# A change to a kernel

A Trainium2 kernel in Tile for eight cores. Each change is traced through the code before it is run; then its result is given, and at the end why.

## The inputs

From the reference program:

~~~python
kernel_name = 'mk_sandwich_d1_jaxref_r8_a1e629'
~~~

The reference program's inputs, by name, type and shape, before any split over the cores:

~~~text
L0_attn_x: bfloat16 [4, 256, 256]
L0_attn_Wq: bfloat16 [256, 256]
L0_attn_Wk: bfloat16 [256, 256]
L0_attn_Wv: bfloat16 [256, 256]
L0_attn_Wo: bfloat16 [256, 256]
L0_ffn_ln1_w: bfloat16 [256]
L0_ffn_ln2_w: bfloat16 [256]
L0_ffn_Wq: bfloat16 [256, 4096]
L0_ffn_Wk: bfloat16 [256, 512]
L0_ffn_Wv: bfloat16 [256, 512]
L0_ffn_Wo: bfloat16 [4096, 256]
L0_ffn_Wr: bfloat16 [256, 32]
L0_ffn_expert_bias: bfloat16 [32]
L0_ffn_Wg: bfloat16 [32, 256, 128]
L0_ffn_Wu: bfloat16 [32, 256, 128]
L0_ffn_Wd: bfloat16 [32, 128, 256]
L0_ffn_Wsg: bfloat16 [256, 128]
L0_ffn_Wsu: bfloat16 [256, 128]
L0_ffn_Wsd: bfloat16 [128, 256]
~~~

## The kernel

This version passes the check below. Parts that the changes do not touch are left out, as marked.

~~~python
import math
import numpy as np
import concourse.bass as bass
from concourse import mybir
F32 = mybir.dt.float32
F16 = mybir.dt.float16
BF = mybir.dt.bfloat16
I32 = mybir.dt.int32
AF = mybir.ActivationFunctionType
ALU = mybir.AluOpType
AX = mybir.AxisListType
PE = mybir.EngineType.PE
EPS = 1e-5
SHIFTB = 32.0
CAPA, CAPB = 10.0, 115.0
BIG = 1e4
SCA = 0.25
SCB = 1.0 / math.sqrt(128.0)
NEG = 1e30
def input_shard_spec():
    return {"L0_attn_x": (("core_a", "core_b"), None, None)}
def _tables():
    i = np.arange(128)
    tok = np.stack([2 * i, 2 * i + 1])
    keys = np.arange(256)
# ... lines 26 to 39 left out
    ka, kb = keys[:128], keys[128:]
    ma = (ka[:, None, None] <= qa[None]).astype(np.float64).reshape(128, 128)
    mb = (kb[:, None, None] <= qb[None]).astype(np.float64).reshape(128, 128)
    cen = np.eye(256) - 1.0 / 256
    cen = cen.reshape(2, 128, 256).transpose(1, 0, 2).reshape(128, 512)
    seen = np.stack([ma, np.ones_like(ma), mb], axis=1).reshape(128, 384) > 0
    first = np.concatenate([np.where(seen, CAPA / SCA, -BIG), cen, np.where(seen, CAPB / SCB, -BIG)], axis=1).astype(np.float16)
    return first, np.concatenate(rope, axis=1).astype(np.float16)
def kernel(tc, ins, outs):
    nc = tc.nc
    V, S, G, T = nc.vector, nc.scalar, nc.gpsimd, nc.tensor
    out = outs[0]
    first_np, rope_np = _tables()
    first_d = nc.inline_tensor(first_np, "tabfirst")
    rope_d = nc.inline_tensor(rope_np, "tabrope")
    r = V.partition_id() % 2
    S.preload_act_table_set("natural_log_exp_and_others")
    with (
        tc.sbuf_pool(name="w", bufs=1) as W,
        tc.sbuf_pool(name="tmp", bufs=2) as TMP,
        tc.manual_schedule(engines={PE}),
    ):
        cache = {}
        def tl(name, shape, dt, tag=None):
            if name not in cache:
                kw = {"tag": tag} if tag else {}
                cache[name] = W.tile(shape, dt, name=name, **kw)
            return cache[name]
        x = tl("x", [128, 2, 256], BF)
        nc.sync.dma_start(out=x[:].rearrange("p t d -> p (t d)"), in_=ins["L0_attn_x"][0].rearrange("(i t) d -> i (t d)", t=2))
        wa = {}
        for n, eng in (("Wq", nc.scalar), ("Wk", nc.sync), ("Wv", nc.scalar), ("Wo", nc.sync)):
            wa[n] = tl("a" + n, [128, 2, 256], BF)
            eng.dma_start(out=wa[n][:], in_=ins["L0_attn_" + n].rearrange("(c p) i -> p c i", p=128))
        first = tl("first", [128, 1280], F16)
        nc.sync.dma_start(out=first[:], in_=first_d[:, :])
        limitA = first[:, 0:384].rearrange("p (a q) -> p a q", a=3)
        limitB = first[:, 896:1280].rearrange("p (a q) -> p a q", a=3)
        center = first[:, 384:896].rearrange("p (c n) -> p c n", c=2)
        wk = tl("wk", [128, 2, 512], BF)
        wks = tl("wks", [128, 2, 512], BF)
        wv = tl("wv", [128, 2, 512], BF)
# ... lines 82 to 113 left out
        identb = tl("identb", [128, 128], BF)
        ident = tl("ident", [128, 128], F16)
        ones = tl("ones", [128, 128], BF)
        cst = tl("cst", [128, 8], F32)
        G.memset(identb[:], 1.0)
        G.affine_select(out=identb[:], in_=identb[:], pattern=[[1, 128]], base=0, channel_multiplier=-1, compare_op=ALU.is_equal, fill=0.0)
        G.memset(cst[:, 0:1], EPS)
        G.memset(cst[:, 1:2], -SHIFTB)
        G.memset(cst[:, 2:3], -0.5)
        G.memset(cst[:, 3:4], EPS * EPS)
        G.memset(cst[:, 4:5], 1e-30)
        G.tensor_copy(out=ident[:], in_=identb[:])
        eps_c, shift_c, half_c, eps2_c, tiny_c = (cst[:, i : i + 1] for i in range(5))
        wT = {}
        for n in ("Wq", "Wk"):
            wT[n] = tl("T" + n, [128, 2, 16, 32], BF)
            G.memset(wT[n][:], 0.0)
        wop = tl("wop", [128, 2, 16, 32], BF)
        G.memset(wop[:], 0.0)
        VA = tl("VA", [128, 2, 16, 32], F16)
        G.memset(VA[:], 0.0)
        G.memset(ones[:], 1.0)
        G.tensor_copy(out=wop[:, :, :, 0:16], in_=wa["Wo"][:].rearrange("p o (h d) -> p o h d", d=16))
        ln1 = tl("ln1", [128, 2], BF)
        ln2 = tl("ln2", [128, 2], BF)
        ebias = tl("ebias", [128, 32], BF)
        wr = tl("wr", [128, 2, 32], BF)
        G.dma_start(out=ln1[:], in_=ins["L0_ffn_ln1_w"].rearrange("(c p) -> p c", p=128), allow_slow_non_contiguous=True)
        G.dma_start(out=ln2[:], in_=ins["L0_ffn_ln2_w"].rearrange("(p c) -> p c", c=2))
        G.dma_start(out=ebias[:], in_=ins["L0_ffn_expert_bias"][:].partition_broadcast(128))
        G.dma_start(out=wr[:], in_=ins["L0_ffn_Wr"].rearrange("(p c) n -> p c n", c=2))
# ... lines 145 to 151 left out
        G.tensor_copy(out=ln1f[:], in_=ln1[:])
        G.tensor_copy(out=ln2f[:], in_=ln2[:])
        G.tensor_copy(out=ebf[:], in_=ebias[:])
        cos_o = tl("cos_o", [128, 128], F16)
        sin_o = tl("sin_o", [128, 128], F16)
        limit_o = tl("limit_o", [128, 3, 64], F16)
        def own_tables():
            for dst, src in ((cos_o, cosq), (sin_o, sinq)):
                V.tensor_copy(out=dst[:].rearrange("p (o n) -> p o n", o=1), in_=src.rearrange("p (t n) -> p t n", t=2)[:, bass.ds(r, 1), :])
            V.tensor_copy(out=limit_o[:].rearrange("p a (o n) -> p a o n", o=1), in_=limitB.rearrange("p a (t n) -> p a t n", t=2)[:, :, bass.ds(r, 1), :])
        acc = tl("acc", [128, 10], F32)
        rB = tl("rB", [128, 32], F32)
        def rsqrt(dst, src, n, bias=eps_c, scale=1.0):
            lnv = TMP.tile([128, 2], F32, name="lnv")
            S.activation(lnv[:, 0:n], src, AF.Ln, bias=bias, scale=scale)
            S.activation(dst, lnv[:, 0:n], AF.Exp, scale=-0.5)
        def stats(src, mv):
            st = TMP.tile([128, 6], F32, name="bnst")
            V.bn_stats(out=st[:], in_=src)
            V.bn_aggr(out=mv, in_=st[:])
        def attention(safe, PS, PO):
            def bank():
                return PO.tile([128, 512], F32, name="o", tag="o")
            def warm(n):
                ps = bank()
                for _ in range(n):
                    T.matmul(ps[:], wz[:, 0:128], wz[:], start=True, stop=True)
            def transposes(src, dst, evac):
                pt = PO.tile([128, 2, 256], F32, name="pt", tag="o")
                for c in range(2):
                    for t in range(2):
                        T.matmul(pt[:, c, :].rearrange("p (i t) -> p t i", t=2)[:, t], src[:, t, c * 128 : c * 128 + 128], ident[:], start=True, stop=True)
                    evac(c, dst[:, c, :], pt[:, c, :])
            if not safe:
                warm(4)
                for n in ("Wq", "Wk", "Wv"):
                    pt = PO.tile([128, 2, 2, 128], BF, name="ptw", tag="o")
                    for ic in range(2):
                        for oc in range(2):
                            T.transpose(pt[:, ic, oc, :], wa[n][:, oc, ic * 128 : ic * 128 + 128], identb[:])
                    if n == "Wv":
                        wT[n] = tl("T" + n, [128, 2, 256], BF)
                        S.copy(out=wT[n][:], in_=pt[:].rearrange("p i o q -> p i (o q)"))
                    else:
                        S.copy(out=wT[n][:, :, :, 0:16], in_=pt[:].rearrange("p i o (h d) -> p i (o h) d", d=16))
            mv = tl("mv0", [128, 2, 2], F32)
            rs = tl("rs0", [128, 2], F32)
            for t in range(2):
                stats(x[:, t, :], mv[:, t, :])
            rsqrt(rs[:], mv[:, :, 1], 2)
            h = tl("h", [128, 2, 256], F16)
            for t in range(2):
                V.tensor_scalar(h[:, t, :], x[:, t, :], mv[:, t, 0:1], rs[:, t : t + 1], ALU.subtract, ALU.mult)
            hT = tl("hT", [128, 2, 256], F16)
            transposes(h, hT, lambda c, o, i: (V.tensor_copy if c else S.copy)(out=o, in_=i))
            QK = tl("QK", [128, 4, 2, 256], F16)
            def qk(c):
                ps = bank()
                for i, n in enumerate(("Wq", "Wk")):
                    for ic in range(2):
                        rhs = hT[:, ic, :].rearrange("p (s f t) -> p s t f", s=2, t=2) if i == 0 else hT[:, ic, :]
                        T.matmul(ps[:, i * 256 : i * 256 + 256], wT[n][:, ic, 4 * c : 4 * c + 4, :].rearrange("p h d -> p (h d)"), rhs, start=ic == 0, stop=ic == 1)
                dst = QK[:, c].rearrange("p a q -> p (a q)")
                S.copy(out=dst, in_=ps[:])
            for c in range(4):
                qk(c)
            pv = bank()
            for k in range(2):
                for ic in range(2):
                    T.matmul(pv[:, k * 256 : k * 256 + 256], hT[:, ic, k * 128 : k * 128 + 128], wT["Wv"][:, ic, :], start=ic == 0, stop=ic == 1)
            V.tensor_copy(out=VA[:, :, :, 0:16], in_=pv[:].rearrange("p (k h d) -> p k h d", k=2, d=16))
            PA = tl("big", [128, 6144], F16)[:].rearrange("p (h q) -> p h q", h=16)
            if safe:
                bT = tl("bT", [128, 256], BF)
                V.tensor_scalar(bT[:].rearrange("p (a q) -> p a q", a=2), limitA[:, 0:3:2, :], 0.0, -NEG, ALU.is_lt, ALU.mult)
                bQ = tl("bQ", [128, 2, 128], BF)
                pt = PO.tile([128, 2, 128], BF, name="ptb", tag="o")
                for s in range(2):
                    T.transpose(pt[:, s, :], bT[:, s * 128 : s * 128 + 128], identb[:])
                V.tensor_copy(out=bQ[:], in_=pt[:])
                nmx = tl("nmx", [128, 4], F32)
                nmb = tl("nmb", [128, 4], BF)
                dg = tl("dg", [128, 4, 128], BF)
            def neg_max(ps, col):
                V.tensor_reduce(nmx[:, col : col + 1], ps, axis=AX.X, op=ALU.max, negate=True)
                V.tensor_copy(out=nmb[:, col : col + 1], in_=nmx[:, col : col + 1])
                V.tensor_scalar(nmx[:, col : col + 1], nmb[:, col : col + 1], 1.0, None, ALU.mult)
                V.tensor_scalar(dg[:, col, :], identb[:], nmx[:, col : col + 1], None, ALU.mult)
            def scoresA(hp):
                c, j0 = hp // 2, 2 * (hp % 2)
                ps = PS.tile([128, 2, 512], F32, name="s", tag="s")
                for i in range(2):
                    rows = slice(32 * (j0 + i), 32 * (j0 + i) + 16)
                    q, k = QK[rows, c, 0, :], QK[rows, c, 1, :]
                    if safe:
                        for s in range(2):
                            pm = bank()
                            T.matmul(pm[:, 0 : 128 * (s + 1)], q[:, s * 128 : s * 128 + 128], k[:, 0 : 128 * (s + 1)], start=True, stop=False, skip_group_check=True)
                            T.matmul(pm[:, s * 128 : s * 128 + 128], identb[:], bQ[:, s, :], start=False, stop=True, skip_group_check=True)
                            neg_max(pm[:, 0 : 128 * (s + 1)], 2 * i + s)
                    T.matmul(ps[:, i, 0:256], k[:, 0:128], q, start=True, stop=not safe, skip_group_check=True)
                    T.matmul(ps[:, i, 256:384], k[:, 128:256], q[:, 128:256], start=not safe, stop=not safe, skip_group_check=True)
                    if safe:
                        for s in range(2):
                            T.matmul(ps[:, i, s * 128 : s * 128 + 128], ones[:], dg[:, 2 * i + s, :], start=False, stop=False, skip_group_check=True)
                        T.matmul(ps[:, i, 256:384], ones[:], dg[:, 2 * i + 1, :], start=False, stop=False, skip_group_check=True)
                        T.matmul(ps[:, i, 0:128], identb[:], bT[:, 0:128], start=False, stop=False, skip_group_check=True)
                        T.matmul(ps[:, i, 256:384], identb[:], bT[:, 128:256], start=False, stop=True, skip_group_check=True)
                pa = PA[:, 2 * hp : 2 * hp + 2, :]
                if safe:
                    S.activation(pa, ps[:, :, 0:384], AF.Exp, scale=SCA)
                else:
                    sc = TMP.tile([128, 2, 384], F32, name="scA", tag="f0")
                    V.tensor_tensor(out=sc[:], in0=ps[:, :, 0:384], in1=first[:, 0:384].unsqueeze(1).to_broadcast([128, 2, 384]), op=ALU.min)
                    S.activation(pa, sc[:], AF.Exp, scale=SCA, accum_out=acc[:, 2 + hp : 3 + hp])
            oA, sA = [], []
            def avA(c):
                if c % 2 == 0:
                    oA.append(bank())
                    sA.append(bank())
                for dst, ls in ((oA[-1], VA), (sA[-1], None)):
                    o = dst[:, (c % 2) * 256 : (c % 2) * 256 + 256]
                    for k in range(2):
                        for j in range(4):
                            hd = 4 * c + j
                            lhs = ones[:, 0:32] if ls is None else VA[:, k, hd, :]
                            rows = slice(32 * j, 32 * j + 32)
                            if k == 0:
                                T.matmul(o[rows, :], lhs, PA[:, hd, 0:256], start=True, stop=False, skip_group_check=True)
                            else:
                                T.matmul(o[rows, 128:256], lhs, PA[:, hd, 256:384], start=False, stop=True, skip_group_check=True)
            OAT = tl("OAT", [128, 4, 256], F16)
            def normA(half):
                ln = TMP.tile([128, 512], F32, name="lnS", tag="f0")
                rb = TMP.tile([128, 512], F32, name="rb", tag="f1")
                S.activation(ln[:], sA[half][:], AF.Ln, bias=tiny_c)
                S.activation(rb[:], ln[:], AF.Exp, scale=-1.0, accum_out=acc[:, half : half + 1])
                for i in range(2):
                    V.tensor_tensor(
                        out=OAT[:, 2 * half + i, :].rearrange("p (t s f) -> p s t f", t=2, s=2),
                        in0=oA[half][:, i * 256 : i * 256 + 256].rearrange("p (s t f) -> p s t f", t=2, s=2),
                        in1=rb[:, i * 256 : i * 256 + 256].rearrange("p (s t f) -> p s t f", t=2, s=2),
                        op=ALU.mult,
                    )
            scoresA(0)
            scoresA(1)
            if not safe:
                wT["Wo"] = tl("TWo", [128, 4, 256], F16)
                for c2 in range(2):
                    pw = bank()
                    for i in range(2):
                        c = 2 * c2 + i
                        for oc in range(2):
                            T.matmul(pw[:, i * 256 : i * 256 + 256], wop[:, oc, 4 * c : 4 * c + 4, :].rearrange("p h d -> p (h d)"), center[:, oc, :], start=oc == 0, stop=oc == 1)
                    V.tensor_copy(out=wT["Wo"][:, 2 * c2 : 2 * c2 + 2, :].rearrange("p c n -> p (c n)"), in_=pw[:])
            scoresA(2)
            scoresA(3)
            avA(0)
            scoresA(4)
            scoresA(5)
            avA(1)
            normA(0)
            scoresA(6)
            scoresA(7)
            avA(2)
            avA(3)
            normA(1)
            wo_ps = [bank(), bank()]
            for c2 in range(2):
                for t in range(2):
                    for c in (2 * c2, 2 * c2 + 1):
# ... lines 323 to 343 left out
            def evac_ln1(c, o, i):
                if c:
                    V.tensor_scalar(o, i, ln1f[:, c : c + 1], None, ALU.mult)
                else:
                    S.activation(o, i, AF.Copy, scale=ln1f[:, c : c + 1])
# ... lines 349 to 359 left out
            KR = tl("KR", [128, 4, 2, 256], F16)
            VB = tl("VB", [128, 2, 4, 129], F16)
            if not safe:
                G.memset(VB[:, :, :, 128:129], 1.0)
            def keys(kv):
                ps = bank()
                for a, w in enumerate((wk, wks)):
                    for ic in range(2):
                        T.matmul(ps[:, a * 256 : a * 256 + 256], w[:, ic, kv * 128 : kv * 128 + 128], hbT[:, ic, :], start=ic == 0, stop=ic == 1)
                k16 = TMP.tile([128, 512], F16, name="k16", tag="t0")
                S.copy(out=k16[:], in_=ps[:])
                for a in range(2):
                    eng = G if (a == 1 and kv >= 2) else V
                    m0 = TMP.tile([128, 512], F16, name=f"m{a}", tag=f"t{1 + a}")
                    eng.tensor_tensor(out=m0[:], in0=k16[:], in1=ktab[:, a, :], op=ALU.mult)
                    eng.tensor_tensor(out=KR[:, kv, a, :], in0=m0[:, 0:256], in1=m0[:, 256:512], op=ALU.add)
            def values(k):
                ps = bank()
                for ic in range(2):
                    T.matmul(ps[:], hbT[:, ic, k * 128 : k * 128 + 128], wv[:, ic, :], start=ic == 0, stop=ic == 1)
                S.copy(out=VB[:, k, :, 0:128], in_=ps[:].rearrange("p (v d) -> p v d", v=4))
            QC = tl("big", [128, 6144], F16)[:, 0:4096].rearrange("p (g q) -> p g q", g=8)
            QS = tl("QS", [128, 8, 512], F16)
            def queries(g):
                ps = bank()
                for i in range(4):
                    hd = 4 * g + i
                    for ic in range(2):
                        T.matmul(ps[:, i * 128 : i * 128 + 128], wq[:, ic, hd * 128 : hd * 128 + 128], hbo[:, ic, :], start=ic == 0, stop=ic == 1)
                q16 = TMP.tile([128, 512], F16, name="q16", tag="f1")
                S.copy(out=q16[:], in_=ps[:])
                for dst, tab in ((QC, cos_o), (QS, sin_o)):
                    V.tensor_tensor(
                        out=dst[:, g, :].rearrange("p (h q) -> p h q", h=4),
                        in0=q16[:].rearrange("p (h q) -> p h q", h=4),
                        in1=tab[:].unsqueeze(1).to_broadcast([128, 4, 128]),
                        op=ALU.mult,
                    )
            if safe:
# ... lines 399 to 406 left out
                pt = PO.tile([128, 2, 128], BF, name="ptb", tag="o")
# ... lines 408 to 410 left out
            OB = {}
            OBT = tl("OBT", [128, 32, 128], F16)
            st = {}
            def scoresB(g):
                kv = g // 2
                ps = PS.tile([128, 1024], F32, name="s", tag="s")
                qc, qs = QC[:, g, :], QS[:, g, :]
                half = lambda q: q.rearrange("p (h q) -> p h q", h=4)[:, :, 64:128]
                sa, sb = ps[:, 0:512], ps[:, 512:768]
                if safe:
                    for i in range(4):
                        pm = bank()
                        for a, q in enumerate((qc, qs)):
                            T.matmul(pm[:, 0:256], q[:, i * 128 : i * 128 + 128], KR[:, kv, a, :], start=a == 0, stop=False, skip_group_check=True)
                        T.matmul(pm[:, 0:256], identb[:], bQo[:].rearrange("p a k -> p (a k)"), start=False, stop=True, skip_group_check=True)
                        neg_max(pm[:, 0:256], i)
                T.matmul(sa, KR[:, kv, 0, 0:128], qc, start=True, stop=False, skip_group_check=True)
                T.matmul(sa, KR[:, kv, 1, 0:128], qs, start=False, stop=not safe, skip_group_check=True)
                T.matmul(sb, KR[:, kv, 0, 128:256], half(qc), start=True, stop=False, skip_group_check=True)
                T.matmul(sb, KR[:, kv, 1, 128:256], half(qs), start=False, stop=not safe, skip_group_check=True)
                if safe:
                    T.matmul(sa, ones[:], dg[:].rearrange("p h q -> p (h q)"), start=False, stop=False, skip_group_check=True)
                    T.matmul(sb, ones[:], dg[:, :, 64:128], start=False, stop=False, skip_group_check=True)
                    T.matmul(sa.rearrange("p (h q) -> p h q", h=4)[:, :, 0:64], identb[:], bTo[:, 0, :].unsqueeze(1).to_broadcast([128, 4, 64]), start=False, stop=True, skip_group_check=True)
                    T.matmul(sb, identb[:], bTo[:, 1, :].unsqueeze(1).to_broadcast([128, 4, 64]), start=False, stop=True, skip_group_check=True)
                p = TMP.tile([128, 768], BF, name="pB")
                if safe:
                    S.activation(p[:], ps[:, 0:768], AF.Exp, scale=SCB)
                else:
                    sc = TMP.tile([128, 768], F32, name="sc", tag="f0")
                    V.tensor_tensor(out=sc[:, 0:512].rearrange("p (h s q) -> p h s q", h=4, s=2), in0=sa.rearrange("p (h s q) -> p h s q", h=4, s=2), in1=limit_o[:, 0:2, :].unsqueeze(1).to_broadcast([128, 4, 2, 64]), op=ALU.min)
                    V.tensor_tensor(out=sc[:, 512:768].rearrange("p (h q) -> p h q", h=4), in0=sb.rearrange("p (h q) -> p h q", h=4), in1=limit_o[:, 2, :].unsqueeze(1).to_broadcast([128, 4, 64]), op=ALU.min)
                    S.activation(p[:], sc[:], AF.Exp, scale=SCB, bias=shift_c)
                st[g] = (ps, p)
            def avB(g):
                kv = g // 2
                ps, p = st.pop(g)
                po = bank()
                o3 = po[:, 0:387].rearrange("p (h d) -> p h d", h=3)
                o1 = ps[:, 768:897]
                for i in range(4):
                    o = o3[:, i, :] if i < 3 else o1
                    T.matmul(o, p[:, i * 128 : i * 128 + 128], VB[:, 0, kv, :], start=True, stop=False, skip_group_check=True)
                    T.matmul(o[64:128], p[:, 512 + i * 64 : 576 + i * 64], VB[:, 1, kv, :], start=False, stop=True, skip_group_check=True)
                su = TMP.tile([128, 4], F32, name="su")
                V.tensor_scalar(su[:, 0:3], o3[:, :, 128], 1e-37, None, ALU.max)
                V.tensor_scalar(su[:, 3:4], o1[:, 128:129], 1e-37, None, ALU.max)
                V.reciprocal(rB[:, 4 * g : 4 * g + 4], su[:])
                OB[g] = ob = TMP.tile([128, 4, 128], F16, name="ob")
                V.tensor_tensor(out=ob[:, 0:3, :], in0=o3[:, :, 0:128], in1=rB[:, 4 * g : 4 * g + 3].unsqueeze(2).to_broadcast([128, 3, 128]), op=ALU.mult)
                V.tensor_scalar(ob[:, 3, :], o1[:, 0:128], rB[:, 4 * g + 3 : 4 * g + 4], None, ALU.mult)
            def transB(g):
                pt = PO.tile([128, 512], F16, name="ptB", tag="o")
                for i in range(4):
                    T.transpose(pt[:, i * 128 : i * 128 + 128], OB[g][:, i, :], ident[:])
                S.copy(out=OBT[:, 4 * g : 4 * g + 4, :].rearrange("p h q -> p (h q)"), in_=pt[:])
            pw = PO.tile([128, 256], F32, name="pw", bufs=1)
            def proj(g):
                for hd in range(4 * g, 4 * g + 4):
                    T.matmul(pw[:], OBT[:, hd, :], wo[:, hd, :], start=hd == 0, stop=hd == 31)
            keys(0)
            queries(0)
            keys(1)
            queries(1)
            values(0)
            values(1)
            scoresB(0)
            for g in range(8):
                if g + 2 < 8:
                    queries(g + 2)
                if g < 2:
                    keys(2 + g)
                if g + 1 < 8:
                    scoresB(g + 1)
                avB(g)
                if g >= 1:
                    transB(g - 1)
                if g >= 2:
                    proj(g - 2)
            proj(6)
            if not safe:
                warm(2)
            transB(7)
            proj(7)
            x2 = tl("x2", [128, 256], F32)
            V.tensor_tensor(out=x2[:], in0=pw[:], in1=hso[:], op=ALU.add)
        def moe(safe, PG, PB, PY, check):
# ... lines 498 to 505 left out
            pt = PB.tile([128, 2, 128], F16, name="ptt", tag="b")
            for c in range(2):
                V.tensor_scalar(tt[:, c * 128 : c * 128 + 128], x2[:].rearrange("p (m c) -> p c m", c=2)[:, c, :], rt[:], None, ALU.mult)
                T.transpose(pt[:, c, :], tt[:, c * 128 : c * 128 + 128], ident[:])
                if c:
                    V.tensor_scalar(tT[:, c, :], pt[:, c, :], ln2f[:, c : c + 1], None, ALU.mult)
                else:
                    S.activation(tT[:, c, :], pt[:, c, :], AF.Copy, scale=ln2f[:, c : c + 1])
            pz = PB.tile([128, 32], F32, name="pz", tag="b")
            for c in range(2):
                T.matmul(pz[:], tT[:, c, :], wr[:, c, :], start=c == 0, stop=c == 1)
            units = [None] + list(range(8))
            gus, acts = {}, {}
            def gate_up(u):
                n = 1 if u is None else 4
                ps = PG.tile([128, 2, 512], F32, name="g", tag="g")
                for gu in range(2):
                    for i in range(n):
                        for c in range(2):
                            if u is None:
                                lhs = (wsg, wsu)[gu][:, c, :]
                            else:
                                e = 4 * u + i
                                lhs = (wg, wu)[gu][e // 8][:, e % 8, c, :]
                            T.matmul(ps[:, gu, i * 128 : i * 128 + 128], lhs, tT[:, c, :], start=c == 0, stop=c == 1)
                gus[u] = ps
            gate_up(None)
            gate_up(0)
            gate_up(1)
            sg = tl("sg", [128, 32], F32)
            S.activation(sg[:], pz[:], AF.Exp, scale=-1.0)
            V.tensor_scalar(sg[:], sg[:], 1.0, None, ALU.add)
            rr = tl("rr", [128, 32], F32)
            V.reciprocal(rr[:], sg[:])
# ... lines 540 to 550 left out
            py = PY.tile([128, 256], F32, name="py")
            wnT = tl("wnT", [32, 128], F16)
            WB = tl("big", [128, 6144], F16)[:, 0:4096].rearrange("p (g q) -> p g q", g=8)
            ptw = PB.tile([32, 128], F16, name="ptw2", tag="b")
            T.transpose(ptw[:], wn[:], ident[:])
            V.tensor_copy(out=wnT[:], in_=ptw[:])
            def bcast(u):
                pb = PB.tile([128, 512], F32, name="pb", tag="b")
                for i in range(4):
                    T.matmul(pb[:, i * 128 : i * 128 + 128], ident[0:32, 4 * u + i : 4 * u + i + 1].to_broadcast([32, 128]), wnT[:], start=True, stop=True)
                S.copy(out=WB[:, u, :], in_=pb[:])
            def activate(u):
                n = 1 if u is None else 4
                ps = gus.pop(u)
                sl = TMP.tile([128, 512], F16, name="sl", tag="t0")
                act = TMP.tile([128, 512], BF, name="act", tag="t1")
                S.activation(sl[:, 0 : n * 128], ps[:, 0, 0 : n * 128], AF.Silu)
                if u is None:
                    V.tensor_tensor(out=act[:, 0:128], in0=ps[:, 1, 0:128], in1=sl[:, 0:128], op=ALU.mult)
                else:
                    sw = TMP.tile([128, 512], F16, name="sw", tag="t2")
                    V.tensor_tensor(out=sw[:], in0=sl[:], in1=WB[:, u, :], op=ALU.mult)
                    V.tensor_tensor(out=act[:], in0=ps[:, 1, :], in1=sw[:], op=ALU.mult)
                acts[u] = act
            def down(u):
                act = acts.pop(u)
                for i in range(1 if u is None else 4):
                    rhs = wsd[:] if u is None else wd[(4 * u + i) // 8][:, (4 * u + i) % 8, :]
                    T.matmul(py[:], act[:, i * 128 : i * 128 + 128], rhs, start=u is None, stop=u == 7 and i == 3)
            activate(None)
            bcast(0)
            activate(0)
            bcast(1)
            activate(1)
            for k in range(2, 8):
                gate_up(k)
                bcast(k)
                down(units[k - 2])
                activate(k)
            S.preload_act_table_set("natural_log_exp_and_others")
            found = check(PB) if check else None
            down(5)
            down(6)
            down(7)
            y = tl("y", [128, 256], F32)
            V.tensor_tensor(out=y[:], in0=py[:], in1=x2[:], op=ALU.add)
            return found
        def layer(safe, check=None):
            with tc.psum_pool(name="ps", bufs=2) as PS, tc.psum_pool(name="po", bufs=3) as PO:
                attention(safe, PS, PO)
            with tc.psum_pool(name="pg", bufs=3) as PG, tc.psum_pool(name="pb", bufs=1) as PB, tc.psum_pool(name="py", bufs=1) as PY:
                return moe(safe, PG, PB, PY, check)
        onef = tl("onef", [128, 1], F32)
        G.memset(onef[:], 1.0)
        def in_range(PB):
            ok = tl("ok", [128, 6], F32)
            okr = tl("okr", [128, 32], F32)
            oki = tl("oki", [1, 1], I32)
            V.tensor_reduce(ok[:, 4:5], acc[:, 2:10], axis=AX.X, op=ALU.add)
            V.tensor_scalar(ok[:, 4:5], ok[:, 4:5], math.exp(CAPA - 0.5), None, ALU.is_lt)
            V.tensor_scalar(okr[:], rB[:], math.exp(SHIFTB - CAPB + 1), None, ALU.is_gt)
            V.scalar_tensor_tensor(okr[:], rB[:], 1e34, okr[:], ALU.is_lt, ALU.mult, accum_out=ok[:, 0:1])
            V.tensor_reduce(ok[:, 1:2], acc[:, 0:2], axis=AX.X, op=ALU.add)
            V.scalar_tensor_tensor(ok[:, 3:4], ok[:, 1:2], 100.0, ok[:, 4:5], ALU.is_lt, ALU.mult)
            V.scalar_tensor_tensor(ok[:, 3:4], ok[:, 0:1], 32.0, ok[:, 3:4], ALU.is_ge, ALU.mult)
            pk = PB.tile([1, 1], F32, name="pk", tag="b")
# ... lines 617 to 622 left out
        ry = tl("ry", [128, 1], F32)
        def finish():
            y = cache["y"]
            stats(y[:], mvy[:])
            rsqrt(ry[:], mvy[:, 1:2], 1)
            V.tensor_scalar(y[:], y[:], mvy[:, 0:1], ry[:], ALU.subtract, ALU.mult)
            V.tensor_tensor(out=mine[:], in0=y[:], in1=cache["x1o"][:], op=ALU.add)
        oki = layer(False, in_range)
        good = nc.values_load(oki[0:1, 0:1])
# ... lines 632 to 642 left out
~~~

## The check

Each version is built for the chip and then run in the instruction-level simulator with its race detector on. The run must end, and the outputs must be finite and agree with the reference within bounds. A version can fail by a data race, a semaphore race, a deadlock, NaN or inf, wrong values, a read of memory that it has not written, or a refusal by the build. The simulator fills memory that was never written with NaN and refuses most reads of bytes that still belong to an earlier tile. Tile gives a tile its slot at its first write; tiles of one tag take their slots in the order in which the code first writes them, while other ready work may be reordered; a deadlock over slots is found when the kernel is built.

## Change 1, to the kernel above

~~~diff
--- before.py
+++ after.py
@@ -9,10 +9,12 @@
 AF = mybir.ActivationFunctionType
 ALU = mybir.AluOpType
 AX = mybir.AxisListType
-PE = mybir.EngineType.PE
+PE, ACT, DVE = mybir.EngineType.PE, mybir.EngineType.Activation, mybir.EngineType.DVE
 EPS = 1e-5
 SHIFTB = 32.0
-CAPA, CAPB = 10.0, 115.0
+CAPB = 115.0
+CLIP = 3.75
+LNS = 2.0**-28
 BIG = 1e4
 SCA = 0.25
 SCB = 1.0 / math.sqrt(128.0)
@@ -43,7 +45,7 @@
     cen = np.eye(256) - 1.0 / 256
     cen = cen.reshape(2, 128, 256).transpose(1, 0, 2).reshape(128, 512)
     seen = np.stack([ma, np.ones_like(ma), mb], axis=1).reshape(128, 384) > 0
-    first = np.concatenate([np.where(seen, CAPA / SCA, -BIG), cen, np.where(seen, CAPB / SCB, -BIG)], axis=1).astype(np.float16)
+    first = np.concatenate([ma, mb, cen, np.where(seen, CAPB / SCB, -BIG)], axis=1).astype(np.float16)
     return first, np.concatenate(rope, axis=1).astype(np.float16)
 def kernel(tc, ins, outs):
     nc = tc.nc
@@ -53,12 +55,12 @@
     first_d = nc.inline_tensor(first_np, "tabfirst")
     rope_d = nc.inline_tensor(rope_np, "tabrope")
     r = V.partition_id() % 2
-    S.preload_act_table_set("natural_log_exp_and_others")
     with (
         tc.sbuf_pool(name="w", bufs=1) as W,
         tc.sbuf_pool(name="tmp", bufs=2) as TMP,
-        tc.manual_schedule(engines={PE}),
+        tc.manual_schedule(engines={PE, ACT, DVE}),
     ):
+        S.preload_act_table_set("natural_log_exp_and_others")
         cache = {}
         def tl(name, shape, dt, tag=None):
             if name not in cache:
@@ -71,11 +73,11 @@
         for n, eng in (("Wq", nc.scalar), ("Wk", nc.sync), ("Wv", nc.scalar), ("Wo", nc.sync)):
             wa[n] = tl("a" + n, [128, 2, 256], BF)
             eng.dma_start(out=wa[n][:], in_=ins["L0_attn_" + n].rearrange("(c p) i -> p c i", p=128))
-        first = tl("first", [128, 1280], F16)
+        first = tl("first", [128, 1152], F16)
         nc.sync.dma_start(out=first[:], in_=first_d[:, :])
-        limitA = first[:, 0:384].rearrange("p (a q) -> p a q", a=3)
-        limitB = first[:, 896:1280].rearrange("p (a q) -> p a q", a=3)
-        center = first[:, 384:896].rearrange("p (c n) -> p c n", c=2)
+        maskA = first[:, 0:256]
+        limitB = first[:, 768:1152].rearrange("p (a q) -> p a q", a=3)
+        center = first[:, 256:768].rearrange("p (c n) -> p c n", c=2)
         wk = tl("wk", [128, 2, 512], BF)
         wks = tl("wks", [128, 2, 512], BF)
         wv = tl("wv", [128, 2, 512], BF)
@@ -117,23 +119,20 @@
         cst = tl("cst", [128, 8], F32)
         G.memset(identb[:], 1.0)
         G.affine_select(out=identb[:], in_=identb[:], pattern=[[1, 128]], base=0, channel_multiplier=-1, compare_op=ALU.is_equal, fill=0.0)
-        G.memset(cst[:, 0:1], EPS)
-        G.memset(cst[:, 1:2], -SHIFTB)
-        G.memset(cst[:, 2:3], -0.5)
-        G.memset(cst[:, 3:4], EPS * EPS)
-        G.memset(cst[:, 4:5], 1e-30)
         G.tensor_copy(out=ident[:], in_=identb[:])
-        eps_c, shift_c, half_c, eps2_c, tiny_c = (cst[:, i : i + 1] for i in range(5))
+        for i, v in enumerate((EPS, -SHIFTB, math.log(LNS), EPS * EPS, 1e-30)):
+            G.memset(cst[:, i : i + 1], v)
+        eps_c, shift_c, lns_c, eps2_c, tiny_c = (cst[:, i : i + 1] for i in range(5))
         wT = {}
         for n in ("Wq", "Wk"):
             wT[n] = tl("T" + n, [128, 2, 16, 32], BF)
             G.memset(wT[n][:], 0.0)
         wop = tl("wop", [128, 2, 16, 32], BF)
+        VA = tl("VA", [128, 2, 16, 32], F16)
         G.memset(wop[:], 0.0)
-        VA = tl("VA", [128, 2, 16, 32], F16)
+        G.tensor_copy(out=wop[:, :, :, 0:16], in_=wa["Wo"][:].rearrange("p o (h d) -> p o h d", d=16))
         G.memset(VA[:], 0.0)
         G.memset(ones[:], 1.0)
-        G.tensor_copy(out=wop[:, :, :, 0:16], in_=wa["Wo"][:].rearrange("p o (h d) -> p o h d", d=16))
         ln1 = tl("ln1", [128, 2], BF)
         ln2 = tl("ln2", [128, 2], BF)
         ebias = tl("ebias", [128, 32], BF)
@@ -159,7 +158,7 @@
             for dst, src in ((cos_o, cosq), (sin_o, sinq)):
                 V.tensor_copy(out=dst[:].rearrange("p (o n) -> p o n", o=1), in_=src.rearrange("p (t n) -> p t n", t=2)[:, bass.ds(r, 1), :])
             V.tensor_copy(out=limit_o[:].rearrange("p a (o n) -> p a o n", o=1), in_=limitB.rearrange("p a (t n) -> p a t n", t=2)[:, :, bass.ds(r, 1), :])
-        acc = tl("acc", [128, 10], F32)
+        acc = tl("acc", [128, 6], F32)
         rB = tl("rB", [128, 32], F32)
         def rsqrt(dst, src, n, bias=eps_c, scale=1.0):
             lnv = TMP.tile([128, 2], F32, name="lnv")
@@ -182,28 +181,32 @@
                     for t in range(2):
                         T.matmul(pt[:, c, :].rearrange("p (i t) -> p t i", t=2)[:, t], src[:, t, c * 128 : c * 128 + 128], ident[:], start=True, stop=True)
                     evac(c, dst[:, c, :], pt[:, c, :])
-            if not safe:
-                warm(4)
-                for n in ("Wq", "Wk", "Wv"):
-                    pt = PO.tile([128, 2, 2, 128], BF, name="ptw", tag="o")
-                    for ic in range(2):
-                        for oc in range(2):
-                            T.transpose(pt[:, ic, oc, :], wa[n][:, oc, ic * 128 : ic * 128 + 128], identb[:])
-                    if n == "Wv":
-                        wT[n] = tl("T" + n, [128, 2, 256], BF)
-                        S.copy(out=wT[n][:], in_=pt[:].rearrange("p i o q -> p i (o q)"))
-                    else:
-                        S.copy(out=wT[n][:, :, :, 0:16], in_=pt[:].rearrange("p i o (h d) -> p i (o h) d", d=16))
+            def weight(n):
+                pt = PO.tile([128, 2, 2, 128], BF, name="ptw", tag="o")
+                for ic in range(2):
+                    for oc in range(2):
+                        T.transpose(pt[:, ic, oc, :], wa[n][:, oc, ic * 128 : ic * 128 + 128], identb[:])
+                if n == "Wv":
+                    wT[n] = tl("T" + n, [128, 2, 256], BF)
+                    V.tensor_copy(out=wT[n][:], in_=pt[:].rearrange("p i o q -> p i (o q)"))
+                else:
+                    S.mul(wT[n][:, :, :, 0:16], pt[:].rearrange("p i o (h d) -> p i (o h) d", d=16), 0.5 if n == "Wq" else 2.0)
             mv = tl("mv0", [128, 2, 2], F32)
             rs = tl("rs0", [128, 2], F32)
             for t in range(2):
                 stats(x[:, t, :], mv[:, t, :])
             rsqrt(rs[:], mv[:, :, 1], 2)
+            if not safe:
+                warm(4)
+                weight("Wq")
+                weight("Wk")
             h = tl("h", [128, 2, 256], F16)
             for t in range(2):
                 V.tensor_scalar(h[:, t, :], x[:, t, :], mv[:, t, 0:1], rs[:, t : t + 1], ALU.subtract, ALU.mult)
             hT = tl("hT", [128, 2, 256], F16)
             transposes(h, hT, lambda c, o, i: (V.tensor_copy if c else S.copy)(out=o, in_=i))
+            if not safe:
+                weight("Wv")
             QK = tl("QK", [128, 4, 2, 256], F16)
             def qk(c):
                 ps = bank()
@@ -212,18 +215,25 @@
                         rhs = hT[:, ic, :].rearrange("p (s f t) -> p s t f", s=2, t=2) if i == 0 else hT[:, ic, :]
                         T.matmul(ps[:, i * 256 : i * 256 + 256], wT[n][:, ic, 4 * c : 4 * c + 4, :].rearrange("p h d -> p (h d)"), rhs, start=ic == 0, stop=ic == 1)
                 dst = QK[:, c].rearrange("p a q -> p (a q)")
-                S.copy(out=dst, in_=ps[:])
+                if safe:
+                    S.copy(out=dst, in_=ps[:])
+                else:
+                    V.tensor_scalar(dst, ps[:], CLIP, -CLIP, ALU.min, ALU.max)
+            def clipped(c):
+                sq = TMP.tile([128, 512], F16, name="sqA", tag="t0")
+                qk = QK[:, c].rearrange("p a q -> p (a q)")
+                V.tensor_tensor_reduce(out=sq[:], in0=qk, in1=qk, scale=1.0, scalar=0.0, op0=ALU.mult, op1=ALU.max, accum_out=acc[:, 2 + c : 3 + c])
             for c in range(4):
                 qk(c)
             pv = bank()
             for k in range(2):
                 for ic in range(2):
                     T.matmul(pv[:, k * 256 : k * 256 + 256], hT[:, ic, k * 128 : k * 128 + 128], wT["Wv"][:, ic, :], start=ic == 0, stop=ic == 1)
-            V.tensor_copy(out=VA[:, :, :, 0:16], in_=pv[:].rearrange("p (k h d) -> p k h d", k=2, d=16))
-            PA = tl("big", [128, 6144], F16)[:].rearrange("p (h q) -> p h q", h=16)
+            S.copy(out=VA[:, :, :, 0:16], in_=pv[:].rearrange("p (k h d) -> p k h d", k=2, d=16))
+            PA = tl("big", [128, 6144], F16)[:].bitcast(BF).rearrange("p (h q) -> p h q", h=16)
             if safe:
                 bT = tl("bT", [128, 256], BF)
-                V.tensor_scalar(bT[:].rearrange("p (a q) -> p a q", a=2), limitA[:, 0:3:2, :], 0.0, -NEG, ALU.is_lt, ALU.mult)
+                V.tensor_scalar(bT[:], maskA, 0.5, -NEG, ALU.is_lt, ALU.mult)
                 bQ = tl("bQ", [128, 2, 128], BF)
                 pt = PO.tile([128, 2, 128], BF, name="ptb", tag="o")
                 for s in range(2):
@@ -258,12 +268,10 @@
                         T.matmul(ps[:, i, 0:128], identb[:], bT[:, 0:128], start=False, stop=False, skip_group_check=True)
                         T.matmul(ps[:, i, 256:384], identb[:], bT[:, 128:256], start=False, stop=True, skip_group_check=True)
                 pa = PA[:, 2 * hp : 2 * hp + 2, :]
-                if safe:
-                    S.activation(pa, ps[:, :, 0:384], AF.Exp, scale=SCA)
-                else:
-                    sc = TMP.tile([128, 2, 384], F32, name="scA", tag="f0")
-                    V.tensor_tensor(out=sc[:], in0=ps[:, :, 0:384], in1=first[:, 0:384].unsqueeze(1).to_broadcast([128, 2, 384]), op=ALU.min)
-                    S.activation(pa, sc[:], AF.Exp, scale=SCA, accum_out=acc[:, 2 + hp : 3 + hp])
+                S.activation(pa, ps[:, :, 0:384], AF.Exp, scale=SCA)
+                if not safe:
+                    diag = pa.rearrange("p h (a q) -> p h a q", a=3)[:, :, 0:3:2, :]
+                    V.tensor_tensor(out=diag, in0=diag, in1=maskA.rearrange("p (a q) -> p a q", a=2).unsqueeze(1).to_broadcast([128, 2, 2, 128]), op=ALU.mult)
             oA, sA = [], []
             def avA(c):
                 if c % 2 == 0:
@@ -284,8 +292,8 @@
             def normA(half):
                 ln = TMP.tile([128, 512], F32, name="lnS", tag="f0")
                 rb = TMP.tile([128, 512], F32, name="rb", tag="f1")
-                S.activation(ln[:], sA[half][:], AF.Ln, bias=tiny_c)
-                S.activation(rb[:], ln[:], AF.Exp, scale=-1.0, accum_out=acc[:, half : half + 1])
+                S.activation(ln[:], sA[half][:], AF.Ln, bias=tiny_c, scale=LNS)
+                S.activation(rb[:], ln[:], AF.Exp, scale=-1.0, bias=lns_c, accum_out=acc[:, half : half + 1])
                 for i in range(2):
                     V.tensor_tensor(
                         out=OAT[:, 2 * half + i, :].rearrange("p (t s f) -> p s t f", t=2, s=2),
@@ -293,27 +301,25 @@
                         in1=rb[:, i * 256 : i * 256 + 256].rearrange("p (s t f) -> p s t f", t=2, s=2),
                         op=ALU.mult,
                     )
-            scoresA(0)
-            scoresA(1)
+            def project_weight(c2):
+                pw = bank()
+                for i in range(2):
+                    c = 2 * c2 + i
+                    for oc in range(2):
+                        T.matmul(pw[:, i * 256 : i * 256 + 256], wop[:, oc, 4 * c : 4 * c + 4, :].rearrange("p h d -> p (h d)"), center[:, oc, :], start=oc == 0, stop=oc == 1)
+                V.tensor_copy(out=wT["Wo"][:, 2 * c2 : 2 * c2 + 2, :].rearrange("p c n -> p (c n)"), in_=pw[:])
             if not safe:
                 wT["Wo"] = tl("TWo", [128, 4, 256], F16)
-                for c2 in range(2):
-                    pw = bank()
-                    for i in range(2):
-                        c = 2 * c2 + i
-                        for oc in range(2):
-                            T.matmul(pw[:, i * 256 : i * 256 + 256], wop[:, oc, 4 * c : 4 * c + 4, :].rearrange("p h d -> p (h d)"), center[:, oc, :], start=oc == 0, stop=oc == 1)
-                    V.tensor_copy(out=wT["Wo"][:, 2 * c2 : 2 * c2 + 2, :].rearrange("p c n -> p (c n)"), in_=pw[:])
-            scoresA(2)
-            scoresA(3)
-            avA(0)
-            scoresA(4)
-            scoresA(5)
-            avA(1)
-            normA(0)
-            scoresA(6)
-            scoresA(7)
-            avA(2)
+            for hp in range(8):
+                scoresA(hp)
+                if not safe and hp < 2:
+                    project_weight(hp)
+                if not safe and hp in (2, 3, 5, 6):
+                    clipped((2, 3, 5, 6).index(hp))
+                if hp % 2 == 0 and hp >= 2:
+                    avA(hp // 2 - 1)
+                if hp == 5:
+                    normA(0)
             avA(3)
             normA(1)
             wo_ps = [bank(), bank()]
@@ -369,7 +375,7 @@
                 k16 = TMP.tile([128, 512], F16, name="k16", tag="t0")
                 S.copy(out=k16[:], in_=ps[:])
                 for a in range(2):
-                    eng = G if (a == 1 and kv >= 2) else V
+                    eng = G if (a == 1 and kv >= 1) else V
                     m0 = TMP.tile([128, 512], F16, name=f"m{a}", tag=f"t{1 + a}")
                     eng.tensor_tensor(out=m0[:], in0=k16[:], in1=ktab[:, a, :], op=ALU.mult)
                     eng.tensor_tensor(out=KR[:, kv, a, :], in0=m0[:, 0:256], in1=m0[:, 256:512], op=ALU.add)
@@ -388,8 +394,8 @@
                         T.matmul(ps[:, i * 128 : i * 128 + 128], wq[:, ic, hd * 128 : hd * 128 + 128], hbo[:, ic, :], start=ic == 0, stop=ic == 1)
                 q16 = TMP.tile([128, 512], F16, name="q16", tag="f1")
                 S.copy(out=q16[:], in_=ps[:])
-                for dst, tab in ((QC, cos_o), (QS, sin_o)):
-                    V.tensor_tensor(
+                for dst, tab, eng in ((QC, cos_o, V), (QS, sin_o, V if g < 3 else G)):
+                    eng.tensor_tensor(
                         out=dst[:, g, :].rearrange("p (h q) -> p h q", h=4),
                         in0=q16[:].rearrange("p (h q) -> p h q", h=4),
                         in1=tab[:].unsqueeze(1).to_broadcast([128, 4, 128]),
@@ -433,18 +439,23 @@
                     T.matmul(sb, ones[:], dg[:, :, 64:128], start=False, stop=False, skip_group_check=True)
                     T.matmul(sa.rearrange("p (h q) -> p h q", h=4)[:, :, 0:64], identb[:], bTo[:, 0, :].unsqueeze(1).to_broadcast([128, 4, 64]), start=False, stop=True, skip_group_check=True)
                     T.matmul(sb, identb[:], bTo[:, 1, :].unsqueeze(1).to_broadcast([128, 4, 64]), start=False, stop=True, skip_group_check=True)
+                sc = None
+                if not safe:
+                    sc = TMP.tile([128, 768], F32, name="sc", tag="f0")
+                    V.tensor_tensor(out=sc[:, 0:512].rearrange("p (h s q) -> p h s q", h=4, s=2), in0=sa.rearrange("p (h s q) -> p h s q", h=4, s=2), in1=limit_o[:, 0:2, :].unsqueeze(1).to_broadcast([128, 4, 2, 64]), op=ALU.min)
+                    V.tensor_tensor(out=sc[:, 512:768].rearrange("p (h q) -> p h q", h=4), in0=sb.rearrange("p (h q) -> p h q", h=4), in1=limit_o[:, 2, :].unsqueeze(1).to_broadcast([128, 4, 64]), op=ALU.min)
+                st[g] = (ps, sc)
+            def expB(g):
+                ps, sc = st[g]
                 p = TMP.tile([128, 768], BF, name="pB")
                 if safe:
                     S.activation(p[:], ps[:, 0:768], AF.Exp, scale=SCB)
                 else:
-                    sc = TMP.tile([128, 768], F32, name="sc", tag="f0")
-                    V.tensor_tensor(out=sc[:, 0:512].rearrange("p (h s q) -> p h s q", h=4, s=2), in0=sa.rearrange("p (h s q) -> p h s q", h=4, s=2), in1=limit_o[:, 0:2, :].unsqueeze(1).to_broadcast([128, 4, 2, 64]), op=ALU.min)
-                    V.tensor_tensor(out=sc[:, 512:768].rearrange("p (h q) -> p h q", h=4), in0=sb.rearrange("p (h q) -> p h q", h=4), in1=limit_o[:, 2, :].unsqueeze(1).to_broadcast([128, 4, 64]), op=ALU.min)
                     S.activation(p[:], sc[:], AF.Exp, scale=SCB, bias=shift_c)
                 st[g] = (ps, p)
             def avB(g):
                 kv = g // 2
-                ps, p = st.pop(g)
+                ps, p = st[g]
                 po = bank()
                 o3 = po[:, 0:387].rearrange("p (h d) -> p h d", h=3)
                 o1 = ps[:, 768:897]
@@ -452,13 +463,16 @@
                     o = o3[:, i, :] if i < 3 else o1
                     T.matmul(o, p[:, i * 128 : i * 128 + 128], VB[:, 0, kv, :], start=True, stop=False, skip_group_check=True)
                     T.matmul(o[64:128], p[:, 512 + i * 64 : 576 + i * 64], VB[:, 1, kv, :], start=False, stop=True, skip_group_check=True)
+                st[g] = (o3, o1)
+            def normB(g):
+                o3, o1 = st.pop(g)
                 su = TMP.tile([128, 4], F32, name="su")
                 V.tensor_scalar(su[:, 0:3], o3[:, :, 128], 1e-37, None, ALU.max)
                 V.tensor_scalar(su[:, 3:4], o1[:, 128:129], 1e-37, None, ALU.max)
                 V.reciprocal(rB[:, 4 * g : 4 * g + 4], su[:])
                 OB[g] = ob = TMP.tile([128, 4, 128], F16, name="ob")
+                V.tensor_scalar(ob[:, 3, :], o1[:, 0:128], rB[:, 4 * g + 3 : 4 * g + 4], None, ALU.mult)
                 V.tensor_tensor(out=ob[:, 0:3, :], in0=o3[:, :, 0:128], in1=rB[:, 4 * g : 4 * g + 3].unsqueeze(2).to_broadcast([128, 3, 128]), op=ALU.mult)
-                V.tensor_scalar(ob[:, 3, :], o1[:, 0:128], rB[:, 4 * g + 3 : 4 * g + 4], None, ALU.mult)
             def transB(g):
                 pt = PO.tile([128, 512], F16, name="ptB", tag="o")
                 for i in range(4):
@@ -470,24 +484,28 @@
                     T.matmul(pw[:], OBT[:, hd, :], wo[:, hd, :], start=hd == 0, stop=hd == 31)
             keys(0)
             queries(0)
-            keys(1)
+            scoresB(0)
             queries(1)
+            expB(0)
             values(0)
             values(1)
-            scoresB(0)
+            keys(1)
+            queries(2)
             for g in range(8):
-                if g + 2 < 8:
-                    queries(g + 2)
-                if g < 2:
-                    keys(2 + g)
                 if g + 1 < 8:
                     scoresB(g + 1)
-                avB(g)
                 if g >= 1:
                     transB(g - 1)
-                if g >= 2:
-                    proj(g - 2)
-            proj(6)
+                avB(g)
+                if g + 1 < 8:
+                    expB(g + 1)
+                normB(g)
+                if g >= 1:
+                    proj(g - 1)
+                if g in (1, 3):
+                    keys(2 + g // 2)
+                if g + 3 < 8:
+                    queries(g + 3)
             if not safe:
                 warm(2)
             transB(7)
@@ -531,7 +549,6 @@
                 gus[u] = ps
             gate_up(None)
             gate_up(0)
-            gate_up(1)
             sg = tl("sg", [128, 32], F32)
             S.activation(sg[:], pz[:], AF.Exp, scale=-1.0)
             V.tensor_scalar(sg[:], sg[:], 1.0, None, ALU.add)
@@ -580,6 +597,7 @@
             activate(None)
             bcast(0)
             activate(0)
+            gate_up(1)
             bcast(1)
             activate(1)
             for k in range(2, 8):
@@ -587,7 +605,6 @@
                 bcast(k)
                 down(units[k - 2])
                 activate(k)
-            S.preload_act_table_set("natural_log_exp_and_others")
             found = check(PB) if check else None
             down(5)
             down(6)
@@ -606,8 +623,8 @@
             ok = tl("ok", [128, 6], F32)
             okr = tl("okr", [128, 32], F32)
             oki = tl("oki", [1, 1], I32)
-            V.tensor_reduce(ok[:, 4:5], acc[:, 2:10], axis=AX.X, op=ALU.add)
-            V.tensor_scalar(ok[:, 4:5], ok[:, 4:5], math.exp(CAPA - 0.5), None, ALU.is_lt)
+            V.tensor_reduce(ok[:, 4:5], acc[:, 2:6], axis=AX.X, op=ALU.max)
+            V.tensor_scalar(ok[:, 4:5], ok[:, 4:5], CLIP * CLIP - 0.05, None, ALU.is_lt)
             V.tensor_scalar(okr[:], rB[:], math.exp(SHIFTB - CAPB + 1), None, ALU.is_gt)
             V.scalar_tensor_tensor(okr[:], rB[:], 1e34, okr[:], ALU.is_lt, ALU.mult, accum_out=ok[:, 0:1])
             V.tensor_reduce(ok[:, 1:2], acc[:, 0:2], axis=AX.X, op=ALU.add)
@@ -623,6 +640,7 @@
         ry = tl("ry", [128, 1], F32)
         def finish():
             y = cache["y"]
+            S.preload_act_table_set("natural_log_exp_and_others")
             stats(y[:], mvy[:])
             rsqrt(ry[:], mvy[:, 1:2], 1)
             V.tensor_scalar(y[:], y[:], mvy[:, 0:1], ry[:], ALU.subtract, ALU.mult)
~~~

### Trace

1. Hunks in order.
 - Constants: ACT and DVE named, CAPA gone, CLIP and LNS added.
 - Table: `[ma, mb, cen, limits]`, 128+128+512+384 = 1152 columns; `first`, `maskA`, `center`, `limitB` resliced.
 - ACT and DVE join PE in manual order; the table preload moves inside.
 - `cst` column 2 becomes log(LNS). The GpSimd `wop` copy moves. `acc` shrinks to 6.
 - Weight transposes become `weight(n)`, with Wq times 0.5 and Wk times 2; Wv goes to DVE.
 - `qk` clips on DVE; `clipped` writes `sqA` (tag t0) and `acc[:, 2:6]`. `VA` is copied by ACT. `PA` is bf16.
 - Exp runs first, then the multiply by `maskA`. `normA` scales by LNS.
 - The attention-A loop is reordered, with `project_weight`.
 - More rotary work goes to GpSimd.
 - `scoresB`/`expB`/`avB`/`normB` are split, and their loop is reordered.
 - MoE: `gate_up(1)` later, preload removed. `in_range` uses max. `finish` preloads.

2. Table slices. 0:256 is mask, 256:768 is `cen`, 768:1152 is limits; all three views match. In `pa`, section a=0 is keys 0–127 with the first queries and a=2 is keys 128–255 with the last, so `0:3:2` meets `ma` and `mb`. Section 1 was all ones, so it needs no mask. The safe path takes `maskA` as [128,256] with `0.5, -NEG, ALU.is_lt`, giving -1e30 where masked. Shapes agree.

3. Can exp overflow before the mask multiplies by zero? Sixteen live dims, each at most 3.75², give 225; times SCA it is 56.25, and exp is about 2.7e24, finite in bf16 and fp32. An fp16 `PA` would have held inf, and inf times 0 is NaN; `.bitcast(BF)` avoids that. The 0.5 and 2 cancel in the product. The safe path does not clip: `if safe: S.copy(...)`, and it subtracts its max.

4. Does the normaliser still give 1/s? `ln = Ln(s*2^-28 + 1e-30)`, then `Exp(-ln + log 2^-28)` is 1/s. The largest s, about 256·2.7e24 = 7e26, becomes 2.6e18. If s is so small that the bias matters, rb is huge and the test `< 100.0` on `acc[:, 0:2]` refuses the fast result. `lns_c` is a [128,1] fp32 column written by the loop over five values. `half_c` and CAPA have no printed use left; unseen lines are not judged.

5. Is every `acc` column written before `in_range`? `clipped` runs at hp = 2, 3, 5, 6 with c = 0..3, so columns 2..5; `normA` fills 0 and 1. The reader takes `acc[:, 2:6]`. Clipped entries square to 14.0625, above 14.0125, so they force the fallback. `sqA` is 1 KiB in t0, as `k16` is; both its inputs are in SBUF from the same tile, starting in the same quadrant.

6. Weights. `weight("Wq")` and `weight("Wk")` come after `rsqrt` and before the h transposes; `qk` reads both afterwards. The zero memsets by GpSimd precede `S.mul` in the code, so tile dependencies order them. `weight("Wv")` precedes `pv`. `project_weight` runs at hp 0 and 1, before the `wo_ps` block; `wT["Wo"]` is defined just above the loop. The safe call reuses the `wT` entries of the fast call.

7. Attention-A slots: PS has two slots of two banks, PO three "o" banks plus `pw`, eight in all. hp=0 and 1: one bank each for `pw`, read by DVE at once. hp=2: `scoresA(2)`, then `avA(0)` takes two banks and reads heads 0–3 (hp 0, 1). hp=4: `avA(1)` needs hp 2, 3. hp=5: `normA(0)` reads both banks. hp=6: `avA(2)` takes two more; their former owners' readers were already emitted. `avA(3)` and `normA(1)` end it. In the safe path at hp 3 to 5, oA and sA hold two banks and `pm` cycles through the third, each read by `neg_max` before the next is written. With a rotating slot order, would the next `pm` need oA's bank? The language describes a free pool, and the earlier order had the same two held banks with `pm` between; the free bank serves. No cycle shows.

8. Attention-B, all three engines in code order. Prologue: `keys(0)`, `queries(0)`, `scoresB(0)`, `queries(1)`, `expB(0)`, values, `keys(1)`, `queries(2)`.
 - g=0: `scoresB(1)` takes the second PS slot, reading KR 0 and query 1; `avB(0)` reads p(0); `expB(1)`; `normB(0)`; `queries(3)`.
 - g=1: `scoresB(2)` reuses ps(0), whose last reader `normB(0)` is behind it, and reads KR 1. `transB(0)`, `avB(1)`, `proj(0)`, `keys(2)`.
 - g=3: `scoresB(4)` reads KR 2, from g=1; `keys(3)` is emitted. g=5: `scoresB(6)` reads KR 3.
 - g=7: no scores; `transB(6)`, `avB(7)`, `normB(7)`, `proj(6)`, then `transB(7)` and `proj(7)`.
 All eight projections occur once.

9. Slot waits in that loop. "o": each bank is drained by ACT or DVE instructions emitted before a tile three later. f0: sc(g+1) needs `expB(g-1)`, earlier. `pB`: p(g+1) needs `avB(g-1)`. `ob`: two slots, and `transB(g-1)` precedes `normB(g)`. f1: q16's GpSimd reader is emitted right with it. Every wait points backwards, so in-order queues cannot close a loop.

10. Does o1 at `ps[:, 768:897]` collide with sb in the same bank? `avB` waits for p, p for sc, and sc has read sb. The Trainium skill's PSUM page says `first_mm` clears bits and not data, and every o1 or o3 group finishes both of its matmuls before the next one starts, so no partial sum loses its bits. `st[g]` goes (ps, sc), (ps, p), (o3, o1), popped by `normB`.

11. GpSimd operands: `k16`, `q16`, `ktab`, `sin_o`, `QS`, `KR` are all SBUF, as required by that engine's lack of a PSUM port. The rotary pair works on the same partitions in producer and consumer, so no cross-core share arises.

12. MoE: PG has three slots. None and 0 first, 1 after `activate(0)`, then k=2 onward; each reuse follows an `activate`. `gus[1]` exists before `activate(1)`. PB's single bank goes in code order with its copy after it. Silu leaves another table set active; the Trainium skill says the back end puts a load before every activation that needs one, so the moved preload costs only time.

13. Weighing: no printed line gives a certain fault. The riskiest new access is `PA` through `.bitcast(BF)` with the mask multiply after exp; step 3's bound and the `clipped` guard close it. What is left is builder acceptance of `tensor_tensor_reduce` with max and the unseen lines. The forecast is a pass.

Verdict before the run: it passes the check (chance of passing: 74 in 100).

### Result

The version deadlocked.

~~~text
concourse.bass_interp.DeadlockException: Deadlock detected!
Tile act_1298 (needed by I-1302, InstTensorTensor from kernel.py::590) is waiting for a slot of tag 't1' of pool 'tmp' (bufs=2); all of that tag's slots are held by act_1232, act_1265.
If the tiles on a line above must be live at the same time, raise bufs= for their tag or give some of them another tag.
Core 0, ins I-1306, InstTensorReduce from kernel.py::626 deadlocked waiting for instruction I-1302, InstTensorTensor from kernel.py::590 to start in instruction I-1306
Core 0, ins I-1307, InstTensorScalarPtr from kernel.py::627 deadlocked waiting for instruction I-1306, InstTensorReduce from kernel.py::626 to complete in instruction I-1307
Core 0, ins I-1308, InstTensorScalarPtr from kernel.py::628 deadlocked waiting for instruction I-1307, InstTensorScalarPtr from kernel.py::627 to start in instruction I-1308
Core 0, ins I-1309, InstTensorScalarPtr from kernel.py::629 deadlocked waiting for instruction I-1308, InstTensorScalarPtr from kernel.py::628 to complete in instruction I-1309
Core 0, ins I-1310, InstTensorReduce from kernel.py::630 deadlocked waiting for instruction I-1309, InstTensorScalarPtr from kernel.py::629 to start in instruction I-1310
Core 0, ins I-1311, InstTensorScalarPtr from kernel.py::631 deadlocked waiting for instruction I-1307, InstTensorScalarPtr from kernel.py::627 to complete in instruction I-1311
Core 0, ins I-1311, InstTensorScalarPtr from kernel.py::631 deadlocked waiting for instruction I-1310, InstTensorReduce from kernel.py::630 to complete in instruction I-1311
Core 0, ins I-1312, InstTensorScalarPtr from kernel.py::632 deadlocked waiting for instruction I-1309, InstTensorScalarPtr from kernel.py::629 to complete in instruction I-1312
Core 0, ins I-1312, InstTensorScalarPtr from kernel.py::632 deadlocked waiting for instruction I-1311, InstTensorScalarPtr from kernel.py::631 to complete in instruction I-1312
Core 0, ins I-1314, InstMatmult
~~~

## Trying a fix

I-1302, the write of `act` for unit 7, waits for a slot of tag t1. Its two slots are held by `act_1232` and `act_1265`, units 5 and 6, because the loop's last `down` is `down(4)`. Unit 5 is freed only by `down(5)`, emitted after `check(PB)`. The check's reduce I-1306 stands behind I-1302 on DVE, and its chain feeds the `pk` matmul (likely the cut-off I-1314), which precedes `down(5)` on PE. The cycle is `act` 7, `down(5)`, `pk`, the check, `act` 7. Adding DVE to `tc.manual_schedule(engines={PE, ACT, DVE})` set it off: previously the check's independent DVE work could pass I-1302. A repair must emit `down(5)` before the check. That keeps the manual order and needs no third buffer. The safe call has no check and no such cycle.

~~~diff
--- before.py
+++ after.py
@@ -606,6 +606,6 @@
                 down(units[k - 2])
                 activate(k)
+            down(5)
             found = check(PB) if check else None
-            down(5)
             down(6)
             down(7)
~~~

`down(5)` needs only `act` 5 and earlier PE work, so it runs, frees a t1 slot, and lets I-1302 and then the check proceed. `pk` uses another pool than the open `py` sum, and `down(6)` and `down(7)` follow with their inputs ready. No space is added. The risk is a second fault hidden behind this one, in the safe layer's manual order, the moved table preload or the numeric bounds. Chance of passing: 82 in 100.

The patched version passed the check.

The run confirms that with `down(5)` ahead of the check the build finds no cycle and the outputs agree with the reference; the patched version was not run on a chip. The patch cures the fault. It gives up the check's matmul running ahead of `down(5)`. That this matmul reads the DVE chain is a guess at left-out lines. The try's "must" was too strong: a separate three-buffer tag for `act` is another place to mend, untested. Its sentence about the safe call also rests on a left-out line, since that call is not printed.

## Why change 1 failed

The rule comes from the message: a third tile of a two-slot tag waits until a holder's readers are done, so with engines in code order that release must not stand behind work which waits for the third tile's writer or for anything queued behind that writer. The same `act` tag and the same order of the check before `down(5)` stood in the passing kernel, where `manual_schedule(engines={PE})` left DVE free to run the check's reductions first, since they need only `acc` and `rB`.

On a chip. The build stops while the instructions are being ordered, so no program exists and nothing reaches a chip.

The trace in hindsight. Step 12 went wrong. It followed `gus`, PG's three slots and PB's bank, saying "PB's single bank goes in code order with its copy after it", and never counted `act = TMP.tile([128, 512], BF, name="act", tag="t1")`. Step 9 did count TMP tags, but only for the attention-B loop; its "Every wait points backwards" was not tested in `moe`.

The last trip would have shown it: `units[5]` is 4, and `found = check(PB) if check else None` is printed between `activate(7)` and `down(5)`. `pk`, a [1, 1] PSUM tile made after the DVE lines that write `ok`, pointed to PE work likely to wait for DVE. Step 1 had recorded that DVE joined manual order, yet step 12 did not ask what that fixed. Step 13 then left open only the builder's acceptance of `tensor_tensor_reduce` and the unseen lines, which was false: the wait of the last `act` for a slot was still open.

To carry over. When an engine is added to `manual_schedule`, count every rotating tag through the last loop trip and what follows it. For each tile that needs a busy slot, check that the read releasing that slot does not stand behind work which waits for the tile's writer or for anything behind that writer on its in-order engine.
